# A change to a kernel

A Trainium2 kernel in raw Bass. Each change is traced through the code before it is run; then its result is given, and at the end why.

## The inputs

From the reference program:

~~~python
kernel_name = 'mk_sandwich_d1_jaxref_r8_35c113'
~~~

The reference program's inputs, by name, type and shape:

~~~text
L0_attn_x: float32 [2, 1024, 128]
L0_attn_Wq: float32 [128, 128]
L0_attn_bq: float32 [128]
L0_attn_Wk: float32 [128, 128]
L0_attn_bk: float32 [128]
L0_attn_Wv: float32 [128, 128]
L0_attn_bv: float32 [128]
L0_attn_Wo: float32 [128, 128]
L0_attn_bo: float32 [128]
L0_ffn_Wqkv: float32 [6, 128, 3072]
L0_ffn_q_scale: float32 [6, 64]
L0_ffn_k_scale: float32 [6, 64]
L0_ffn_Wo: float32 [6, 1024, 128]
L0_ffn_ln_g: float32 [6, 128]
L0_ffn_ln_b: float32 [6, 128]
L0_ffn_W1: float32 [6, 128, 682]
L0_ffn_b1: float32 [6, 682]
L0_ffn_W2: float32 [6, 341, 128]
L0_ffn_b2: float32 [6, 128]
~~~

## The kernel

This version passes the check below. Parts that the changes do not touch are left out, as marked.

~~~python
import concourse.bass as bass
from concourse import mybir
from concourse.alu_op_type import AluOpType as ALU
from contextlib import ExitStack
F32 = mybir.dt.float32
BF16 = mybir.dt.bfloat16
ACT = mybir.ActivationFunctionType
AX = mybir.AxisListType
P = 128
B, N = 2, 1024
TOK = B * N
TILES = TOK // P
TPB = TILES // B
CH = 512
CHUNKS = TOK // CH
CPB = CHUNKS // B
DEPTH, HEADS, HD, WIN = 6, 16, 64, 32
INNER = HEADS * HD
PAIRS = HEADS // 2
HALF = INNER // 2
FF = 341
FB = 114
FBLK = [(0, 114), (114, 114), (228, 113)]
NW = P // WIN
LA_HD = 8
LA_EPS, LN_EPS, L2_EPS = 1e-6, 1e-5, 1e-12
LN_PRE = 3 * CHUNKS
LN_FIN = LN_PRE + CHUNKS * DEPTH
def tcol(t):
    return t * P + t // TPB + 1
def ccol(c):
    return c * CH + c // CPB + 1
def program(nc, x, Wq, bq, Wk, bk, Wv, bv, Wo, bo, Wqkv, q_scale, k_scale, Wo6, ln_g, ln_b,
            W1, b1, W2, b2, c_mats, c_rot, c_mask, out):
    ctx = ExitStack()
    with ctx:
        def sb(name, shape, dt=F32):
            return ctx.enter_context(nc.sbuf_tensor(name, shape, dt))
        def sem(name):
            return ctx.enter_context(nc.semaphore(name))
        seeded = []
        def cnt(name):
            seeded.append(sem(name))
            return seeded[-1]
        def cnt2(name):
            return [cnt(f"{name}{i}") for i in range(2)]
        mats = sb("mats", [P, 4, P])
        ident, centre, blocks, ones_m = (mats[:, i, :] for i in range(4))
        ident_b = sb("ident_b", [P, P], BF16)
        mask_f = sb("mask_f", [P, 2, HD])
        mask = sb("mask", [P, TILES, HD], BF16)
        keep = sb("keep", [P, TILES])
        minus_half = sb("minus_half", [P, HEADS])
        rot_base = sb("rot_base", [P, TPB, 2, P])
        rot_tab = sb("rot_tab", [P, TPB, 2, P])
        scales = sb("scales", [P, 2, P])
        x1 = sb("x1", [P, TOK])
        xin = sb("xin", [P, TOK + B + 2])
        xmid = sb("xmid", [P, TOK + B + 2])
# ... lines 60 to 68 left out
        xs = sb("xs", [P, 2, P])
        xsv = sb("xsv", [P, 2, P])
        sq = sb("sq", [P, 2, 2 * HALF])
        rotA = sb("rotA", [P, 2, 2 * HALF])
        rotB = sb("rotB", [P, 2, 2 * HALF])
        nsq = sb("nsq", [P, 2, HEADS])
        nrm = sb("nrm", [P, 2, HEADS])
        rinv = sb("rinv", [P, 2, HEADS])
        rq = sb("rq", [P, 2, HEADS])
        qT = sb("qT", [P, PAIRS, P])
        kT = sb("kT", [P, PAIRS, WIN + P])
        V = sb("V", [P, 2, INNER])
        prob = sb("prob", [P, HEADS, 2 * WIN])
        mx = sb("mx", [P, HEADS])
        ssum = sb("ssum", [P, HEADS])
        rsum = sb("rsum", [P, HEADS])
        PT = sb("PT", [P, HEADS, P])
        PTp = sb("PTp", [P, HEADS, WIN])
        oT = sb("oT", [P, PAIRS, P])
        ln_sqb = sb("ln_sqb", [P, CH])
        ln_xcb = sb("ln_xcb", [P, CH])
        ln_ve = sb("ln_ve", [P, 4])
        ln_r = sb("ln_r", [P, 4])
# ... lines 92 to 95 left out
        ps = ctx.enter_context(nc.psum_tensor("ps", [P, 8, CH], F32))
# ... lines 97 to 119 left out
        ln_cen, ln_sq, ln_var, ln_eps, ln_pow, ln_bc, ln_mul, ln_out = map(
            cnt, ["ln_cen", "ln_sq", "ln_var", "ln_eps", "ln_pow", "ln_bc", "ln_mul", "ln_out"])
# ... lines 122 to 124 left out
            cnt, ["la_sum", "la_bd", "la_num", "la_den", "la_rden", "la_att", "la_y", "la_ysb", "la_x1"])
        tab_done = cnt("tab_done")
        xs_done, xsv_done = cnt("xs_done"), cnt("xsv_done")
        qk_done, sq_done, prod_done, nsq_done = map(cnt2, ["qk_done", "sq_done", "prod_done", "nsq_done"])
        add_done, kmul_done, r_done = map(cnt2, ["add_done", "kmul_done", "r_done"])
        pool_own = cnt("pool_own")
        nrm_done = cnt2("nrm_done")
        tq_done, tq_evac, tk_done, tk_evac = map(cnt2, ["tq_done", "tq_evac", "tk_done", "tk_evac"])
        kprev = cnt2("kprev")
        v_done, v_evac, av_done, o_evac = map(cnt2, ["v_done", "v_evac", "av_done", "o_evac"])
        s_done, scaled, mx_done, sub_done, exp_done, sum_done, rs_done, norm_done, pt_done, y_done, xmid_done = map(
            cnt, ["s_done", "scaled", "mx_done", "sub_done", "exp_done", "sum_done", "rs_done", "norm_done",
                  "pt_done", "y_done", "xmid_done"])
# ... lines 138 to 142 left out
        def _(sp):
# ... lines 144 to 161 left out
            with sp.Fori(0, DEPTH) as l:
# ... lines 163 to 165 left out
                for qk, s in ((0, q_scale), (1, k_scale)):
# ... lines 167 to 170 left out
                    sp.dma_start(scales[:, 1, o + 32:o + 64], row[0:32].partition_broadcast(P)).then_inc(s_wattn, 16)
                sp.wait_ge(y_done, l * TILES + 1)
                sp.dma_start(wo[:], Wo6[bass.ds(l, 1), :, :].rearrange("a (k p) n -> (a p) k n", p=P)).then_inc(s_wattn, 16)
                sp.wait_ge(xout_done, l * CHUNKS + 1)
                sp.dma_start(w1[:], W1[bass.ds(l, 1), :, :].rearrange("a p n -> (a p) n")).then_inc(s_wffn, 16)
                w2l = W2[bass.ds(l, 1), :, :].rearrange("a k n -> (a k) n")
                b1l = b1[bass.ds(l, 1), :].rearrange("a n -> (a n)")
                sp.dma_start(w2[:, 0:2, :], w2l[0:228, :].rearrange("(m k) n -> k m n", m=2)).then_inc(s_wffn, 16)
                sp.dma_start(w2[0:113, 2, :], w2l[228:341, :]).then_inc(s_wffn, 16)
                for dst, o in ((b1a, 0), (b1g, FF)):
                    sp.dma_start(dst[:, 0:2], b1l[o:o + 228].rearrange("(m k) -> k m", m=2),
                                 allow_slow_non_contiguous=True).then_inc(s_wffn, 16)
                    sp.dma_start(dst[0:113, 2:3], b1l[o + 228:o + 341].rearrange("(k a) -> k a", a=1)).then_inc(s_wffn, 16)
                for dst, src in ((lng, ln_g), (lnb, ln_b), (b2c, b2)):
                    sp.dma_start(dst[:], src[bass.ds(l, 1), :].rearrange("a (p q) -> (a p) q", q=1)).then_inc(s_wffn, 16)
            sp.sem_inc(s_out, 16)
            outr = out.rearrange("b (c i p) f -> (b c) p i f", i=4, p=P)
            with sp.Fori(0, CHUNKS) as c:
                sp.wait_ge(fin_copied, c + 2)
                sp.dma_start(outr[bass.ds(c, 1), :, :, :].rearrange("a p i f -> (a p) i f"), ost).then_inc(s_out, 16)
            sp.wait_ge(s_out, 16 * CHUNKS + 16)
        N_WATTN, N_WFFN = 8 * 16, 10 * 16
        @block.gpsimd
        def _(pool):
            gp = nc.gpsimd
            own = [0]
            gp.memset(minus_half[:], -0.5).then_inc(init_p, 1)
            gp.memset(PT[:], 0.0).then_inc(init_p, 1)
            gp.memset(kT[:], 0.0).then_inc(init_p, 1)
            gp.memset(V[:], 0.0).then_inc(init_p, 1)
            pool.wait_ge(init_p, 4)
            def ln(n):
                pool.wait_ge(ln_eps, n + 2)
                gp.tensor_tensor(ln_r[:], ln_ve[:], minus_half[:, 0:4], ALU.pow).then_inc(ln_pow, 1)
            with pool.Fori(0, B) as b:
                for cc in range(CPB):
                    c = b * CPB + cc
                    ln(b * 6 + cc)
                    pool.wait_ge(la_qexp, c + 2)
                    gp.tensor_tensor(phiQ[:, cc, :], relu_t, min_t, ALU.add).then_inc(la_phiq, 1)
                    pool.wait_ge(la_kexp, c + 2)
                    gp.tensor_tensor(phiK, relu_t, min_t, ALU.add).then_inc(la_phik, 1)
                for cc in range(CPB):
                    ln(b * 6 + 2 + 2 * cc)
                    ln(b * 6 + 3 + 2 * cc)
            def unit(l, t, p, h):
                pool.wait_ge(prod_done[h], l * TILES + t + 2)
                gp.tensor_tensor(rotA[:, h, :], rotA[:, h, :], rotB[:, h, :], ALU.add).then_inc(add_done[h], 1)
                pool.wait_ge(nsq_done[h], l * TILES + t + 2)
                gp.tensor_tensor(rinv[:, h, :], nsq[:, h, :], minus_half[:], ALU.pow).then_inc(pool_own, 1)
                pool.wait_ge(pool_own, (l * TILES + t) * 2 + h + 2)
                kk = rotA[:, h, HALF:].rearrange("p (a d) -> p a d", d=HD)
                gp.tensor_tensor(kk, kk, rinv[:, h, 8:16].unsqueeze(2).broadcast_to([P, 8, HD]),
                                 ALU.mult).then_inc(kmul_done[h], 1)
                gp.tensor_scalar(rq[:, p, 8 * h:8 * h + 8], rinv[:, h, 0:8], 8.0, None, ALU.mult).then_inc(r_done[h], 1)
            def slot(l, t, p, qk, mid, av):
                if qk:
                    unit(l, t, p, 0)
                if av:
                    pool.wait_ge(rs_done, l * TILES + t)
                    gp.tensor_tensor(prob[:], prob[:], rsum[:].unsqueeze(2).broadcast_to([P, HEADS, 2 * WIN]),
                                     ALU.mult).then_inc(norm_done, 1)
                if qk:
                    unit(l, t, p, 1)
                if mid:
                    pool.wait_ge(mx_done, l * TILES + t + 1)
                    gp.tensor_tensor(prob[:], prob[:], mx[:].unsqueeze(2).broadcast_to([P, HEADS, 2 * WIN]),
                                     ALU.subtract).then_inc(sub_done, 1)
            with pool.Fori(0, DEPTH) as l:
                pool.wait_ge(s_wattn, l * N_WATTN + N_WATTN)
                if True:
                    pool.wait_ge(s_const, 48)
                pool.wait_ge(prod_done[1], l * TILES + 1)
                for part in range(2):
                    ins = gp.tensor_tensor(rot_tab[:, :, part, :], rot_base[:, :, part, :],
                                           scales[:, part, :].unsqueeze(1).broadcast_to([P, TPB, P]), ALU.mult)
                ins.then_inc(tab_done, 1)
                slot(l, 0, 0, True, False, False)
                slot(l, 1, 1, True, True, False)
# ... lines 250 to 259 left out
        def _(act):
            ac = nc.scalar
            def ln(n):
                act.wait_ge(ln_cen, n + 2)
                act.wait_ge(ln_out, n + 1)
                ac.activation(ln_xcb[:], ps[:, 0, :], ACT.Copy)
                ac.activation(ln_sqb[:], ps[:, 0, :], ACT.Square).then_inc(ln_sq, 1)
            act.wait_ge(s_bias, 64)
            with act.Fori(0, B) as b:
                for cc in range(CPB):
# ... lines 270 to 274 left out
                    ac.activation(relu_t, ps[:, 4, :], ACT.Relu, bias=bq_c)
                    ac.activation(min_t, min_t, ACT.Exp).then_inc(la_qexp, 1)
                    act.wait_ge(la_phiq, c + 2)
                    act.wait_ge(la_kb, c + 2)
                    ac.activation(relu_t, kz, ACT.Relu)
                    act.wait_ge(la_kmin, c + 2)
                    ac.activation(min_t, min_t, ACT.Exp).then_inc(la_kexp, 1)
                for cc in range(CPB):
                    c = b * CPB + cc
                    act.wait_ge(la_y, c + 2)
                    act.wait_ge(ln_cen, b * 6 + 2 + 2 * cc + 1)
                    ac.activation(ysb, ps[:, 5, :], ACT.Identity, bias=bo_c).then_inc(la_ysb, 1)
                    ln(b * 6 + 2 + 2 * cc)
                    ln(b * 6 + 3 + 2 * cc)
            def sq_unit(l, t, h):
                act.wait_ge(qk_done[h], l * TILES + t + 2)
                act.wait_ge(nsq_done[h], l * TILES + t + 1)
                ac.activation(sq[:, h, :], ps[:, 0:2, :].rearrange("p a n -> p (a n)"), ACT.Square).then_inc(sq_done[h], 1)
            def evac_tq(l, t, h):
                act.wait_ge(tq_done[h], l * TILES + t + 2)
                act.wait_ge(s_done, l * TILES + t + 1)
                ac.activation(qT[:, 4 * h:4 * h + 4, :], ps[:, 3, :].rearrange("p (a n) -> p a n", a=4),
                              ACT.Copy).then_inc(tq_evac[h], 1)
            def evac_tk(l, t, h):
                ac.activation(kT[:, 4 * h:4 * h + 4, 0:WIN], kT[:, 4 * h:4 * h + 4, P:P + WIN], ACT.Copy,
                              scale=keep[:, bass.ds(t, 1)]).then_inc(kprev[h], 1)
                act.wait_ge(kprev[h], l * TILES + t + 2)
                act.wait_ge(tk_done[h], l * TILES + t + 2)
                ac.activation(kT[:, 4 * h:4 * h + 4, WIN:], ps[:, 3, :].rearrange("p (a n) -> p a n", a=4),
                              ACT.Copy).then_inc(tk_evac[h], 1)
            def evac_v(l, t, p, h):
                act.wait_ge(v_done[h], l * TILES + t + 2)
                act.wait_ge(av_done[1], l * TILES + t + 1)
                ac.activation(V[:, p, h * HALF:(h + 1) * HALF], ps[:, 2, :], ACT.Copy).then_inc(v_evac[h], 1)
            def evac_o(l, t, h):
                act.wait_ge(av_done[h], l * TILES + t + 2)
                act.wait_ge(y_done, l * TILES + t + 1)
                ac.activation(oT[:, 4 * h:4 * h + 4, :], ps[:, 6 + h, :].rearrange("p (a n) -> p a n", a=4),
                              ACT.Copy).then_inc(o_evac[h], 1)
            def slot(l, t, p, qk, mid, av):
                if av:
                    act.wait_ge(sub_done, l * TILES + t)
                    ac.activation(prob[:], prob[:], ACT.Exp).then_inc(exp_done, 1)
                if qk:
                    sq_unit(l, t, 0)
                if mid:
                    evac_tq(l, t - 1, 1)
                if av:
                    evac_v(l, t - 2, p, 0)
                if mid:
                    evac_tk(l, t - 1, 1)
                if av:
                    evac_v(l, t - 2, p, 1)
                if qk:
                    sq_unit(l, t, 1)
                    evac_tq(l, t, 0)
                if av:
                    evac_o(l, t - 2, 0)
                if qk:
                    evac_tk(l, t, 0)
                if av:
                    evac_o(l, t - 2, 1)
            act.wait_ge(init_p, 4)
# ... lines 338 to 361 left out
        def _(dve):
# ... lines 363 to 373 left out
            def ln_a(n):
                dve.wait_ge(ln_var, n + 2)
                ve.tensor_scalar(ln_ve[:], ps[:, 1, 0:4], LN_EPS, None, ALU.add).then_inc(ln_eps, 1)
            def ln_b(n, dst, affine=False):
                dve.wait_ge(ln_bc, n + 2)
                if not affine:
                    ve.tensor_tensor(dst, ps[:, 2, :], ln_xcb[:], ALU.mult).then_inc(ln_out, 1)
                else:
                    ve.tensor_tensor(dst, ps[:, 2, :], ln_xcb[:], ALU.mult).then_inc(ln_mul, 1)
                    dve.wait_ge(ln_mul, n - LN_PRE + 2)
                    ve.tensor_scalar(dst, dst, lng[:], lnb[:], ALU.mult, ALU.add).then_inc(ln_out, 1)
# ... lines 385 to 388 left out
            with dve.Fori(0, B) as b:
                for cc in range(CPB):
# ... lines 391 to 406 left out
                    dve.wait_ge(la_phiq, c + 2)
                    ve.tensor_scalar(min_t, kz, 0.0, None, ALU.min).then_inc(la_kmin, 1)
                dve.wait_ge(la_sum, b + 2)
                ve.tensor_tensor(KVbd, ps[:, 7, 0:P], blocks, ALU.mult)
                ve.tensor_scalar(Zbd, blocks, ps[:, 7, P:P + 1], None, ALU.mult).then_inc(la_bd, 1)
                for cc in range(CPB):
                    c = b * CPB + cc
                    dve.wait_ge(la_den, c + 2)
                    ve.tensor_scalar(rden, ps[:, 4, :], LA_EPS, None, ALU.add).then_inc(la_rden, 1)
                    dve.wait_ge(la_rden, 2 * c + 2)
                    ve.reciprocal(rden, rden).then_inc(la_rden, 1)
                    dve.wait_ge(la_rden, 2 * c + 3)
                    ve.tensor_tensor(att, ps[:, 3, :], rden, ALU.mult).then_inc(la_att, 1)
                    n = b * 6 + 2 + 2 * cc
                    ln_a(n)
                    ln_b(n, xn[:, 1, :])
                    dve.wait_ge(ln_out, n + 2)
                    ve.tensor_tensor(x1[:, bass.ds(c * CH, CH)], x1[:, bass.ds(c * CH, CH)], xn[:, 1, :],
                                     ALU.add).then_inc(la_x1, 1)
                    ln_a(n + 1)
                    ln_b(n + 1, xin[:, bass.ds(ccol(c), CH)])
            def shift(dst, src, col, width):
                ve.tensor_copy(dst[0:64, :], src[0:64, bass.ds(col, width)])
                return ve.tensor_copy(dst[64:P, :], src[64:P, bass.ds(col - 1, width)])
            def products(l, t, h):
                dve.wait_ge(sq_done[h], l * TILES + t + 2)
                dve.wait_ge(tk_done[h], l * TILES + t + 1)
                tt = t % TPB
                tab = rot_tab[:, bass.ds(tt, 1), :, :].rearrange("p a s n -> p (a s) n")
                qk = ps[:, 0:2, :].rearrange("p a (h d) -> p a h d", d=HD)
                ve.tensor_tensor(rotA[:, h, :].rearrange("p (a h d) -> p a h d", a=2, d=HD), qk,
                                 tab[:, 0, :].rearrange("p (a d) -> p a d", a=2).unsqueeze(2).broadcast_to([P, 2, 8, HD]),
                                 ALU.mult)
                swapped = ps[:, 0:2, :].rearrange("p a (h x f) -> p (a h) x f", x=2, f=32)[:, :, ::-1, :]
                ve.tensor_tensor(rotB[:, h, :].rearrange("p (a h d) -> p a h d", a=2, d=HD), swapped,
                                 tab[:, 1, :].rearrange("p (a d) -> p a d", a=2).unsqueeze(2).broadcast_to([P, 2, 8, HD]),
                                 ALU.mult).then_inc(prod_done[h], 1)
                ve.tensor_reduce(nrm[:, h, :], sq[:, h, :].rearrange("p (a d) -> p a d", d=HD), AX.X,
                                 ALU.add).then_inc(nrm_done[h], 1)
                dve.wait_ge(nrm_done[h], l * TILES + t + 2)
                dve.wait_ge(r_done[h], l * TILES + t + 1)
                ve.tensor_scalar(nsq[:, h, :], nrm[:, h, :], L2_EPS * L2_EPS, None, ALU.max).then_inc(nsq_done[h], 1)
            def slot(l, t, p, qk, mid, av, more):
                if qk:
                    products(l, t, 0)
                if av:
                    dve.wait_ge(exp_done, l * TILES + t)
                    ve.tensor_reduce(ssum[:], prob[:], AX.X, ALU.add).then_inc(sum_done, 1)
                    dve.wait_ge(sum_done, l * TILES + t)
                    ve.reciprocal(rsum[:], ssum[:]).then_inc(rs_done, 1)
                if qk:
                    products(l, t, 1)
                if more:
                    dve.wait_ge(qk_done[1], l * TILES + t + 1)
                    shift(xs[:, 1 - p, :], xin, tcol(t + 1), P).then_inc(xs_done, 1)
                if mid:
                    if not (isinstance(t, int) and t < 3):
                        dve.wait_ge(v_done[1], l * TILES + t - 1)
                    shift(xsv[:, 1 - p, :], xin, tcol(t - 1), P).then_inc(xsv_done, 1)
                if av:
                    dve.wait_ge(norm_done, l * TILES + t)
                    dve.wait_ge(av_done[1], l * TILES + t - 1)
                    for w in range(NW):
                        q0 = WIN * w
                        ve.transpose(PT[q0:q0 + WIN, :, q0:q0 + WIN], prob[q0:q0 + WIN, :, WIN:])
                        if w:
                            last = ve.transpose(PT[q0 - WIN:q0, :, q0:q0 + WIN], prob[q0:q0 + WIN, :, 0:WIN])
                        else:
                            ve.transpose(PTp[P - WIN:P, :, :], prob[0:WIN, :, 0:WIN])
                    last.then_inc(pt_done, 1)
                if mid:
                    dve.wait_ge(s_done, l * TILES + t + 1)
                    dve.wait_ge(r_done[1], l * TILES + t + 1)
                    if av:
                        dve.wait_ge(pt_done, l * TILES + t)
                    ve.tensor_tensor(prob[:].rearrange("p (e a) n -> p e a n", e=2),
                                     ps[:, 4:6, :].rearrange("p e (a n) -> p e a n", n=2 * WIN),
                                     rq[:, 1 - p, :].rearrange("p (a e) -> p e a", e=2).unsqueeze(3)
                                     .broadcast_to([P, 2, PAIRS, 2 * WIN]), ALU.mult).then_inc(scaled, 1)
                    dve.wait_ge(scaled, l * TILES + t + 1)
                    ve.tensor_reduce(mx[:], prob[:], AX.X, ALU.max).then_inc(mx_done, 1)
                if av:
                    dve.wait_ge(y_done, l * TILES + t)
                    col = tcol(t - 2)
                    ve.tensor_tensor(xmid[:, bass.ds(col, P)], ps[:, 2, 0:P], xin[:, bass.ds(col, P)],
                                     ALU.add).then_inc(xmid_done, 1)
            with dve.Fori(0, DEPTH) as l:
                dve.wait_ge(xout_done, l * CHUNKS + 1)
                dve.wait_ge(ln_out, LN_PRE + l * CHUNKS + 1)
                dve.wait_ge(tab_done, l + 2)
                shift(xs[:, 0, :], xin, tcol(0), P).then_inc(xs_done, 1)
                slot(l, 0, 0, True, False, False, True)
                slot(l, 1, 1, True, True, False, True)
                with dve.Fori(0, TILES // 2 - 2) as j:
# ... lines 501 to 506 left out
                dve.wait_ge(s_wffn, l * N_WFFN + N_WFFN)
                dve.wait_ge(xmid_done, l * TILES + TILES + 1)
                n = LN_PRE + l * CHUNKS
                shift(xsf, xmid, ccol(0), CH).then_inc(xsf_done, 1)
                ln_a(n)
                ln_b(n, xn[:, 0, :], True)
                for c in range(CHUNKS):
                    more = c + 1 < CHUNKS
                    if more:
                        dve.wait_ge(ln_cen, n + c + 2)
                        shift(xsf, xmid, ccol(c + 1), CH).then_inc(xsf_done, 1)
                    for m, (_, fb) in enumerate(FBLK):
                        k = 3 * c + m
# ... lines 520 to 522 left out
                        ve.scalar_tensor_tensor(hm[0:fb, m, :], ps[0:fb, 3 + k % 2, :], b1a[0:fb, m:m + 1],
                                                gl[0:fb, k % 2, :], ALU.add, ALU.mult).then_inc(hm_done, 1)
                        if more and m == 0:
                            ln_a(n + c + 1)
# ... lines 527 to 542 left out
        def _(pe):
            te = nc.tensor
            def mm(o, lhsT, rhs, start=True, stop=True, **kw):
                return te.matmul(o, lhsT, rhs, start=start, stop=stop, **kw)
            def tr(o, i):
                return te.matmul(o, i, ident, start=True, stop=True, is_transpose=True)
            def ln_a(n, src):
                mm(ps[:, 0, :], centre, src).then_inc(ln_cen, 1)
            def ln_b(n):
                pe.wait_ge(ln_sq, n + 2)
                for i in range(4):
                    ins = mm(ps[:, 1, i:i + 1], ln_sqb[:, i * P:(i + 1) * P], ones_m[:, 0:1])
                ins.then_inc(ln_var, 1)
            def ln_c(n):
                pe.wait_ge(ln_pow, n + 2)
                pe.wait_ge(ln_out, n + 1)
                for i in range(4):
                    ins = tr(ps[:, 2, i * P:(i + 1) * P], ln_r[:, i:i + 1].broadcast_to([P, P]))
                ins.then_inc(ln_bc, 1)
# ... lines 562 to 567 left out
            with pe.Fori(0, B) as b:
# ... lines 569 to 593 left out
                for cc in range(CPB):
                    c = b * CPB + cc
                    n = b * 6 + 2 + 2 * cc
                    pe.wait_ge(la_att, c + 1)
                    mm(ps[:, 3, :], KVbd, phiQ[:, cc, :]).then_inc(la_num, 1)
                    mm(ps[:, 4, :], Zbd, phiQ[:, cc, :]).then_inc(la_den, 1)
                    pe.wait_ge(la_att, c + 2)
                    mm(ps[:, 5, :], wT[:, 3, :], att).then_inc(la_y, 1)
                    pe.wait_ge(la_ysb, c + 2)
                    ln_a(n, ysb)
# ... lines 604 to 608 left out
                    ln_c(n + 1)
            def qk(l, t, p, h):
                if h == 0:
                    pe.wait_ge(xs_done, l * TILES + t + 2)
                pe.wait_ge(prod_done[1 - h], l * TILES + t + h + 1)
                pe.wait_ge(sq_done[1 - h], l * TILES + t + h + 1)
                for a in range(2):
                    o = a * INNER + h * HALF
                    ins = mm(ps[:, a, :], xs[:, p, :], wqkv[:, o:o + HALF])
                ins.then_inc(qk_done[h], 1)
            def tq(l, t, h):
                pe.wait_ge(add_done[h], l * TILES + t + 2)
                pe.wait_ge(tk_evac[1 - h], l * TILES + t + h + 1)
                for i in range(4):
                    ins = tr(ps[:, 3, i * P:(i + 1) * P], rotA[:, h, i * P:(i + 1) * P])
                ins.then_inc(tq_done[h], 1)
            def tk(l, t, h):
                pe.wait_ge(kmul_done[h], l * TILES + t + 2)
                pe.wait_ge(tq_evac[h], l * TILES + t + 2)
                for i in range(4):
                    ins = tr(ps[:, 3, i * P:(i + 1) * P], rotA[:, h, HALF + i * P:HALF + (i + 1) * P])
                ins.then_inc(tk_done[h], 1)
            def v(l, t, p, h):
                if h == 0:
                    pe.wait_ge(xsv_done, l * TILES + t + 2)
                    pe.wait_ge(xmid_done, l * TILES + t + 1)
                else:
                    pe.wait_ge(v_evac[0], l * TILES + t + 2)
                o = 2 * INNER + h * HALF
                mm(ps[:, 2, :], xsv[:, p, :], wqkv[:, o:o + HALF]).then_inc(v_done[h], 1)
            def scores(l, t):
                pe.wait_ge(tk_evac[1], l * TILES + t + 2)
                pe.wait_ge(scaled, l * TILES + t + 1)
                for e in range(2):
                    mm(ps[:, 4 + e, :], ident_b[:], mask[:, bass.ds(t, 1), :].broadcast_to([P, PAIRS, 2 * WIN]),
                       stop=False, skip_group_check=True)
                for a in range(PAIRS):
                    for w in range(NW):
                        for e in range(2):
                            last = a == PAIRS - 1 and w == NW - 1 and e == 1
                            ins = mm(ps[WIN * w:WIN * w + WIN, 4 + e, a * 64:a * 64 + 64],
                                     qT[64 * e:64 * e + 64, a, WIN * w:WIN * w + WIN],
                                     kT[64 * e:64 * e + 64, a, WIN * w:WIN * w + 2 * WIN],
                                     start=False, stop=True, skip_group_check=True)
                ins.then_inc(s_done, 1)
            def av(l, t, p, h):
                pe.wait_ge(v_evac[1], l * TILES + t + 2)
                pe.wait_ge(o_evac[h], l * TILES + t + 1)
                pe.wait_ge(pt_done, l * TILES + t + 2)
                for i in range(4):
                    for e in range(2):
                        a = 4 * h + i
                        o = (2 * a + e) * HD
                        dst = ps[64 * e:64 * e + 64, 6 + h, i * P:(i + 1) * P]
                        mm(dst, V[:, p, o:o + HD], PT[:, e * PAIRS + a, :], stop=False, skip_group_check=True)
                        ins = mm(dst[:, 0:WIN], V[P - WIN:P, 1 - p, o:o + HD], PTp[P - WIN:P, e * PAIRS + a, :],
                                 start=False, skip_group_check=True)
                ins.then_inc(av_done[h], 1)
            def project(l, t):
                pe.wait_ge(o_evac[0], l * TILES + t + 2)
                pe.wait_ge(o_evac[1], l * TILES + t + 2)
                for a in range(PAIRS):
                    ins = mm(ps[:, 2, 0:P], wo[:, a, :], oT[:, a, :], start=(a == 0), stop=(a == PAIRS - 1))
                ins.then_inc(y_done, 1)
            def slot(l, t, p, has_qk, mid, has_av):
                if has_qk:
                    qk(l, t, p, 0)
                if mid:
                    tq(l, t - 1, 1)
                if has_av:
                    v(l, t - 2, p, 0)
                if mid:
                    tk(l, t - 1, 1)
                if has_av:
                    v(l, t - 2, p, 1)
                if has_qk:
                    qk(l, t, p, 1)
                if mid:
                    scores(l, t - 1)
                if has_qk:
                    tq(l, t, 0)
                if has_av:
                    av(l, t - 2, p, 0)
                if has_qk:
                    tk(l, t, 0)
                if has_av:
                    av(l, t - 2, p, 1)
                    project(l, t - 2)
            pe.wait_ge(init_v, 4)
# ... lines 698 to 745 left out
_INS = ['L0_attn_x', 'L0_attn_Wq', 'L0_attn_bq', 'L0_attn_Wk', 'L0_attn_bk', 'L0_attn_Wv', 'L0_attn_bv',
# ... lines 747 to 771 left out
def kernel(**inputs):
# ... lines 773 to 779 left out
    for name, a in given.items():
        arrays[f"in_{name}"] = a
        args.append(nc.dram_tensor(f"in_{name}", a.shape, mybir.dt.from_np(a.dtype), kind="ExternalInput").ap())
    o = nc.dram_tensor("out_0", (B, N, P), F32, kind="ExternalOutput").ap()
# ... lines 784 to 787 left out
~~~

## The check

Each version is built for the chip and then run in the instruction-level simulator with its race detector on. The run must end, and the outputs must be finite and agree with the reference within bounds. A version can fail by a data race, a semaphore race, a deadlock, NaN or inf, wrong values, a read of memory that it has not written, or a refusal by the build. The simulator fills memory that was never written with NaN and refuses most reads of bytes that still belong to an earlier tile. The race detector takes semaphore waits and drains, with what follows from them, as order. Queue order serves between TensorE's matmuls and transposes, except in the row-tile case below; on another engine it does not order a compute instruction's write after an earlier compute instruction's read, whatever the distance. It also counts as data races, when nothing orders them, two engines on one PSUM bank and 32-partition quadrant, reads included; two matmuls from different row tiles of one tiling mode into one bank and quadrant; and two Pool instructions in which different Q7 cores both read or both write the same 16 partitions, the cores being counted from each operand's start partition. A wait on an engine's compute instruction covers its earlier compute instructions. Most reads of SBUF or PSUM bytes last written under another tensor's name are refused, padding included.

## Change 1, to the kernel above

~~~diff
--- before.py
+++ after.py
@@ -4,6 +4,7 @@
 from contextlib import ExitStack
 F32 = mybir.dt.float32
 BF16 = mybir.dt.bfloat16
+I32 = mybir.dt.int32
 ACT = mybir.ActivationFunctionType
 AX = mybir.AxisListType
 P = 128
@@ -24,6 +25,7 @@
 NW = P // WIN
 LA_HD = 8
 LA_EPS, LN_EPS, L2_EPS = 1e-6, 1e-5, 1e-12
+RSQRT_BITS = 1597463007.0
 LN_PRE = 3 * CHUNKS
 LN_FIN = LN_PRE + CHUNKS * DEPTH
 def tcol(t):
@@ -50,7 +52,10 @@
         mask_f = sb("mask_f", [P, 2, HD])
         mask = sb("mask", [P, TILES, HD], BF16)
         keep = sb("keep", [P, TILES])
-        minus_half = sb("minus_half", [P, HEADS])
+        minus_half = sb("minus_half", [P, 2, HEADS])
+        one_half = sb("one_half", [P, 2, HEADS])
+        newt_z = sb("newt_z", [P, 2, HEADS])
+        newt_u = sb("newt_u", [P, 2, HEADS])
         rot_base = sb("rot_base", [P, TPB, 2, P])
         rot_tab = sb("rot_tab", [P, TPB, 2, P])
         scales = sb("scales", [P, 2, P])
@@ -74,7 +79,7 @@
         nsq = sb("nsq", [P, 2, HEADS])
         nrm = sb("nrm", [P, 2, HEADS])
         rinv = sb("rinv", [P, 2, HEADS])
-        rq = sb("rq", [P, 2, HEADS])
+        rq = sb("rq", [P, 2, 2, 8])
         qT = sb("qT", [P, PAIRS, P])
         kT = sb("kT", [P, PAIRS, WIN + P])
         V = sb("V", [P, 2, INNER])
@@ -83,7 +88,7 @@
         ssum = sb("ssum", [P, HEADS])
         rsum = sb("rsum", [P, HEADS])
         PT = sb("PT", [P, HEADS, P])
-        PTp = sb("PTp", [P, HEADS, WIN])
+        PTp = sb("PTp", [P, HEADS, 2 * WIN])
         oT = sb("oT", [P, PAIRS, P])
         ln_sqb = sb("ln_sqb", [P, CH])
         ln_xcb = sb("ln_xcb", [P, CH])
@@ -125,9 +130,10 @@
             cnt, ["la_sum", "la_bd", "la_num", "la_den", "la_rden", "la_att", "la_y", "la_ysb", "la_x1"])
         tab_done = cnt("tab_done")
         xs_done, xsv_done = cnt("xs_done"), cnt("xsv_done")
-        qk_done, sq_done, prod_done, nsq_done = map(cnt2, ["qk_done", "sq_done", "prod_done", "nsq_done"])
-        add_done, kmul_done, r_done = map(cnt2, ["add_done", "kmul_done", "r_done"])
-        pool_own = cnt("pool_own")
+        qk_done, sq_done, prod_done = map(cnt2, ["qk_done", "sq_done", "prod_done"])
+        nsq_done = cnt("nsq_done")
+        add_done = cnt2("add_done")
+        kmul_done, r_done, guess_done, newton, newton2 = map(cnt, ["kmul_done", "r_done", "guess_done", "newton", "newton2"])
         nrm_done = cnt2("nrm_done")
         tq_done, tq_evac, tk_done, tk_evac = map(cnt2, ["tq_done", "tq_evac", "tk_done", "tk_evac"])
         kprev = cnt2("kprev")
@@ -195,13 +201,15 @@
             gp = nc.gpsimd
             own = [0]
             gp.memset(minus_half[:], -0.5).then_inc(init_p, 1)
+            gp.memset(one_half[:], 1.5)
+            gp.memset(PTp[:], 0.0)
             gp.memset(PT[:], 0.0).then_inc(init_p, 1)
             gp.memset(kT[:], 0.0).then_inc(init_p, 1)
             gp.memset(V[:], 0.0).then_inc(init_p, 1)
             pool.wait_ge(init_p, 4)
             def ln(n):
                 pool.wait_ge(ln_eps, n + 2)
-                gp.tensor_tensor(ln_r[:], ln_ve[:], minus_half[:, 0:4], ALU.pow).then_inc(ln_pow, 1)
+                gp.tensor_tensor(ln_r[:], ln_ve[:], minus_half[:, 0, 0:4], ALU.pow).then_inc(ln_pow, 1)
             with pool.Fori(0, B) as b:
                 for cc in range(CPB):
                     c = b * CPB + cc
@@ -213,29 +221,47 @@
                 for cc in range(CPB):
                     ln(b * 6 + 2 + 2 * cc)
                     ln(b * 6 + 3 + 2 * cc)
-            def unit(l, t, p, h):
+            def add(l, t, h):
                 pool.wait_ge(prod_done[h], l * TILES + t + 2)
                 gp.tensor_tensor(rotA[:, h, :], rotA[:, h, :], rotB[:, h, :], ALU.add).then_inc(add_done[h], 1)
-                pool.wait_ge(nsq_done[h], l * TILES + t + 2)
-                gp.tensor_tensor(rinv[:, h, :], nsq[:, h, :], minus_half[:], ALU.pow).then_inc(pool_own, 1)
-                pool.wait_ge(pool_own, (l * TILES + t) * 2 + h + 2)
-                kk = rotA[:, h, HALF:].rearrange("p (a d) -> p a d", d=HD)
-                gp.tensor_tensor(kk, kk, rinv[:, h, 8:16].unsqueeze(2).broadcast_to([P, 8, HD]),
-                                 ALU.mult).then_inc(kmul_done[h], 1)
-                gp.tensor_scalar(rq[:, p, 8 * h:8 * h + 8], rinv[:, h, 0:8], 8.0, None, ALU.mult).then_inc(r_done[h], 1)
+            def norms(l, t, p):
+                pool.wait_ge(guess_done, l * TILES + t + 2)
+                done = (l * TILES + t) * 12 + 1
+                for it in range(3):
+                    if it:
+                        pool.wait_ge(newton, done + 4 * it)
+                    gp.tensor_tensor(newt_z[:], rinv[:], rinv[:], ALU.mult).then_inc(newton, 1)
+                    pool.wait_ge(newton, done + 4 * it + 1)
+                    gp.tensor_tensor(newt_u[:], newt_z[:], nsq[:], ALU.mult).then_inc(newton, 1)
+                    pool.wait_ge(newton, done + 4 * it + 2)
+                    gp.tensor_tensor(newt_z[:], newt_u[:], minus_half[:], ALU.mult).then_inc(newton, 1)
+                    pool.wait_ge(newton, done + 4 * it + 3)
+                    gp.tensor_tensor(newt_z[:], newt_z[:], one_half[:], ALU.add).then_inc(newton2, 1)
+                    pool.wait_ge(newton2, (l * TILES + t) * 3 + it + 2)
+                    gp.tensor_tensor(rinv[:], newt_z[:], rinv[:], ALU.mult).then_inc(newton, 1)
+                pool.wait_ge(newton, done + 12)
+                kk = rotA[:, :, HALF:].rearrange("p h (a d) -> p h a d", d=HD)
+                gp.tensor_tensor(kk, kk, rinv[:, :, 8:16].unsqueeze(3).broadcast_to([P, 2, 8, HD]),
+                                 ALU.mult).then_inc(kmul_done, 1)
+                gp.tensor_scalar(rq[:, p, :, :], rinv[:, :, 0:8], 8.0, None, ALU.mult).then_inc(r_done, 1)
+            def normalise(l, t):
+                pool.wait_ge(rs_done, l * TILES + t + 2)
+                gp.tensor_tensor(prob[:], prob[:], rsum[:].unsqueeze(2).broadcast_to([P, HEADS, 2 * WIN]),
+                                 ALU.mult).then_inc(norm_done, 1)
+            def less_max(l, t):
+                pool.wait_ge(mx_done, l * TILES + t + 2)
+                gp.tensor_tensor(prob[:], prob[:], mx[:].unsqueeze(2).broadcast_to([P, HEADS, 2 * WIN]),
+                                 ALU.subtract).then_inc(sub_done, 1)
             def slot(l, t, p, qk, mid, av):
+                if av:
+                    normalise(l, t - 2)
                 if qk:
-                    unit(l, t, p, 0)
-                if av:
-                    pool.wait_ge(rs_done, l * TILES + t)
-                    gp.tensor_tensor(prob[:], prob[:], rsum[:].unsqueeze(2).broadcast_to([P, HEADS, 2 * WIN]),
-                                     ALU.mult).then_inc(norm_done, 1)
+                    add(l, t, 0)
+                if mid:
+                    less_max(l, t - 1)
                 if qk:
-                    unit(l, t, p, 1)
-                if mid:
-                    pool.wait_ge(mx_done, l * TILES + t + 1)
-                    gp.tensor_tensor(prob[:], prob[:], mx[:].unsqueeze(2).broadcast_to([P, HEADS, 2 * WIN]),
-                                     ALU.subtract).then_inc(sub_done, 1)
+                    add(l, t, 1)
+                    norms(l, t, p)
             with pool.Fori(0, DEPTH) as l:
                 pool.wait_ge(s_wattn, l * N_WATTN + N_WATTN)
                 if True:
@@ -288,7 +314,7 @@
                     ln(b * 6 + 3 + 2 * cc)
             def sq_unit(l, t, h):
                 act.wait_ge(qk_done[h], l * TILES + t + 2)
-                act.wait_ge(nsq_done[h], l * TILES + t + 1)
+                act.wait_ge(nrm_done[h], l * TILES + t + 1)
                 ac.activation(sq[:, h, :], ps[:, 0:2, :].rearrange("p a n -> p (a n)"), ACT.Square).then_inc(sq_done[h], 1)
             def evac_tq(l, t, h):
                 act.wait_ge(tq_done[h], l * TILES + t + 2)
@@ -311,27 +337,30 @@
                 act.wait_ge(y_done, l * TILES + t + 1)
                 ac.activation(oT[:, 4 * h:4 * h + 4, :], ps[:, 6 + h, :].rearrange("p (a n) -> p a n", a=4),
                               ACT.Copy).then_inc(o_evac[h], 1)
+            def exps(l, t):
+                act.wait_ge(sub_done, l * TILES + t + 2)
+                ac.activation(prob[:], prob[:], ACT.Exp).then_inc(exp_done, 1)
             def slot(l, t, p, qk, mid, av):
-                if av:
-                    act.wait_ge(sub_done, l * TILES + t)
-                    ac.activation(prob[:], prob[:], ACT.Exp).then_inc(exp_done, 1)
                 if qk:
                     sq_unit(l, t, 0)
                 if mid:
+                    evac_tq(l, t - 1, 0)
+                if av:
+                    evac_v(l, t - 2, p, 0)
+                if mid:
                     evac_tq(l, t - 1, 1)
                 if av:
-                    evac_v(l, t - 2, p, 0)
+                    evac_v(l, t - 2, p, 1)
+                if mid:
+                    evac_tk(l, t - 1, 0)
+                if qk:
+                    sq_unit(l, t, 1)
                 if mid:
                     evac_tk(l, t - 1, 1)
                 if av:
-                    evac_v(l, t - 2, p, 1)
-                if qk:
-                    sq_unit(l, t, 1)
-                    evac_tq(l, t, 0)
-                if av:
                     evac_o(l, t - 2, 0)
-                if qk:
-                    evac_tk(l, t, 0)
+                if mid:
+                    exps(l, t - 1)
                 if av:
                     evac_o(l, t - 2, 1)
             act.wait_ge(init_p, 4)
@@ -431,8 +460,7 @@
             def products(l, t, h):
                 dve.wait_ge(sq_done[h], l * TILES + t + 2)
                 dve.wait_ge(tk_done[h], l * TILES + t + 1)
-                tt = t % TPB
-                tab = rot_tab[:, bass.ds(tt, 1), :, :].rearrange("p a s n -> p (a s) n")
+                tab = rot_tab[:, bass.ds(t % TPB, 1), :, :].rearrange("p a s n -> p (a s) n")
                 qk = ps[:, 0:2, :].rearrange("p a (h d) -> p a h d", d=HD)
                 ve.tensor_tensor(rotA[:, h, :].rearrange("p (a h d) -> p a h d", a=2, d=HD), qk,
                                  tab[:, 0, :].rearrange("p (a d) -> p a d", a=2).unsqueeze(2).broadcast_to([P, 2, 8, HD]),
@@ -443,58 +471,72 @@
                                  ALU.mult).then_inc(prod_done[h], 1)
                 ve.tensor_reduce(nrm[:, h, :], sq[:, h, :].rearrange("p (a d) -> p a d", d=HD), AX.X,
                                  ALU.add).then_inc(nrm_done[h], 1)
-                dve.wait_ge(nrm_done[h], l * TILES + t + 2)
-                dve.wait_ge(r_done[h], l * TILES + t + 1)
-                ve.tensor_scalar(nsq[:, h, :], nrm[:, h, :], L2_EPS * L2_EPS, None, ALU.max).then_inc(nsq_done[h], 1)
+            def guess(l, t):
+                dve.wait_ge(nrm_done[1], l * TILES + t + 2)
+                dve.wait_ge(r_done, l * TILES + t + 1)
+                ve.tensor_scalar(nsq[:], nrm[:], L2_EPS * L2_EPS, None, ALU.max).then_inc(nsq_done, 1)
+                dve.wait_ge(nsq_done, l * TILES + t + 2)
+                ve.tensor_scalar(rinv[:].bitcast(I32), nsq[:].bitcast(I32), -0.5, RSQRT_BITS,
+                                 ALU.mult, ALU.add).then_inc(guess_done, 1)
+            def sums(l, t):
+                dve.wait_ge(exp_done, l * TILES + t + 2)
+                ve.tensor_reduce(ssum[:], prob[:], AX.X, ALU.add).then_inc(sum_done, 1)
+                dve.wait_ge(sum_done, l * TILES + t + 2)
+                ve.reciprocal(rsum[:], ssum[:]).then_inc(rs_done, 1)
+            def build_xs(l, t, p):
+                dve.wait_ge(qk_done[1], l * TILES + t)
+                shift(xs[:, p, :], xin, tcol(t), P).then_inc(xs_done, 1)
+            def build_xsv(l, t, p):
+                if not (isinstance(t, int) and t < 2):
+                    dve.wait_ge(v_done[1], l * TILES + t)
+                shift(xsv[:, p, :], xin, tcol(t), P).then_inc(xsv_done, 1)
+            def spread(l, t):
+                dve.wait_ge(norm_done, l * TILES + t + 2)
+                dve.wait_ge(av_done[1], l * TILES + t + 1)
+                for w in range(NW):
+                    q0 = WIN * w
+                    ve.transpose(PT[q0:q0 + WIN, :, q0:q0 + WIN], prob[q0:q0 + WIN, :, WIN:])
+                    if w:
+                        last = ve.transpose(PT[q0 - WIN:q0, :, q0:q0 + WIN], prob[q0:q0 + WIN, :, 0:WIN])
+                    else:
+                        ve.transpose(PTp[P - WIN:P, :, 0:WIN], prob[0:WIN, :, 0:WIN])
+                last.then_inc(pt_done, 1)
+            def scale_and_max(l, t, p):
+                dve.wait_ge(s_done, l * TILES + t + 2)
+                dve.wait_ge(r_done, l * TILES + t + 2)
+                ve.tensor_tensor(prob[:].rearrange("p (e a) n -> p e a n", e=2),
+                                 ps[:, 4:6, :].rearrange("p e (a n) -> p e a n", n=2 * WIN),
+                                 rq[:, p, :, :].rearrange("p h (a e) -> p e (h a)", e=2).unsqueeze(3)
+                                 .broadcast_to([P, 2, PAIRS, 2 * WIN]), ALU.mult).then_inc(scaled, 1)
+                dve.wait_ge(scaled, l * TILES + t + 2)
+                ve.tensor_reduce(mx[:], prob[:], AX.X, ALU.max).then_inc(mx_done, 1)
+            def residual(l, t):
+                dve.wait_ge(y_done, l * TILES + t + 2)
+                col = tcol(t)
+                ve.tensor_tensor(xmid[:, bass.ds(col, P)], ps[:, 2, 0:P], xin[:, bass.ds(col, P)],
+                                 ALU.add).then_inc(xmid_done, 1)
             def slot(l, t, p, qk, mid, av, more):
                 if qk:
                     products(l, t, 0)
                 if av:
-                    dve.wait_ge(exp_done, l * TILES + t)
-                    ve.tensor_reduce(ssum[:], prob[:], AX.X, ALU.add).then_inc(sum_done, 1)
-                    dve.wait_ge(sum_done, l * TILES + t)
-                    ve.reciprocal(rsum[:], ssum[:]).then_inc(rs_done, 1)
+                    spread(l, t - 2)
+                if mid:
+                    scale_and_max(l, t - 1, 1 - p)
                 if qk:
                     products(l, t, 1)
+                    guess(l, t)
                 if more:
-                    dve.wait_ge(qk_done[1], l * TILES + t + 1)
-                    shift(xs[:, 1 - p, :], xin, tcol(t + 1), P).then_inc(xs_done, 1)
-                if mid:
-                    if not (isinstance(t, int) and t < 3):
-                        dve.wait_ge(v_done[1], l * TILES + t - 1)
-                    shift(xsv[:, 1 - p, :], xin, tcol(t - 1), P).then_inc(xsv_done, 1)
+                    build_xs(l, t + 1, 1 - p)
+                if mid:
+                    build_xsv(l, t - 1, 1 - p)
+                    sums(l, t - 1)
                 if av:
-                    dve.wait_ge(norm_done, l * TILES + t)
-                    dve.wait_ge(av_done[1], l * TILES + t - 1)
-                    for w in range(NW):
-                        q0 = WIN * w
-                        ve.transpose(PT[q0:q0 + WIN, :, q0:q0 + WIN], prob[q0:q0 + WIN, :, WIN:])
-                        if w:
-                            last = ve.transpose(PT[q0 - WIN:q0, :, q0:q0 + WIN], prob[q0:q0 + WIN, :, 0:WIN])
-                        else:
-                            ve.transpose(PTp[P - WIN:P, :, :], prob[0:WIN, :, 0:WIN])
-                    last.then_inc(pt_done, 1)
-                if mid:
-                    dve.wait_ge(s_done, l * TILES + t + 1)
-                    dve.wait_ge(r_done[1], l * TILES + t + 1)
-                    if av:
-                        dve.wait_ge(pt_done, l * TILES + t)
-                    ve.tensor_tensor(prob[:].rearrange("p (e a) n -> p e a n", e=2),
-                                     ps[:, 4:6, :].rearrange("p e (a n) -> p e a n", n=2 * WIN),
-                                     rq[:, 1 - p, :].rearrange("p (a e) -> p e a", e=2).unsqueeze(3)
-                                     .broadcast_to([P, 2, PAIRS, 2 * WIN]), ALU.mult).then_inc(scaled, 1)
-                    dve.wait_ge(scaled, l * TILES + t + 1)
-                    ve.tensor_reduce(mx[:], prob[:], AX.X, ALU.max).then_inc(mx_done, 1)
-                if av:
-                    dve.wait_ge(y_done, l * TILES + t)
-                    col = tcol(t - 2)
-                    ve.tensor_tensor(xmid[:, bass.ds(col, P)], ps[:, 2, 0:P], xin[:, bass.ds(col, P)],
-                                     ALU.add).then_inc(xmid_done, 1)
+                    residual(l, t - 2)
             with dve.Fori(0, DEPTH) as l:
                 dve.wait_ge(xout_done, l * CHUNKS + 1)
                 dve.wait_ge(ln_out, LN_PRE + l * CHUNKS + 1)
                 dve.wait_ge(tab_done, l + 2)
-                shift(xs[:, 0, :], xin, tcol(0), P).then_inc(xs_done, 1)
+                build_xs(l, 0, 0)
                 slot(l, 0, 0, True, False, False, True)
                 slot(l, 1, 1, True, True, False, True)
                 with dve.Fori(0, TILES // 2 - 2) as j:
@@ -618,13 +660,19 @@
                 ins.then_inc(qk_done[h], 1)
             def tq(l, t, h):
                 pe.wait_ge(add_done[h], l * TILES + t + 2)
-                pe.wait_ge(tk_evac[1 - h], l * TILES + t + h + 1)
+                if h:
+                    pe.wait_ge(tq_evac[0], l * TILES + t + 2)
+                else:
+                    pe.wait_ge(tk_evac[1], l * TILES + t + 1)
                 for i in range(4):
                     ins = tr(ps[:, 3, i * P:(i + 1) * P], rotA[:, h, i * P:(i + 1) * P])
                 ins.then_inc(tq_done[h], 1)
             def tk(l, t, h):
-                pe.wait_ge(kmul_done[h], l * TILES + t + 2)
-                pe.wait_ge(tq_evac[h], l * TILES + t + 2)
+                pe.wait_ge(kmul_done, l * TILES + t + 2)
+                if h:
+                    pe.wait_ge(tk_evac[0], l * TILES + t + 2)
+                else:
+                    pe.wait_ge(tq_evac[1], l * TILES + t + 2)
                 for i in range(4):
                     ins = tr(ps[:, 3, i * P:(i + 1) * P], rotA[:, h, HALF + i * P:HALF + (i + 1) * P])
                 ins.then_inc(tk_done[h], 1)
@@ -659,10 +707,14 @@
                     for e in range(2):
                         a = 4 * h + i
                         o = (2 * a + e) * HD
-                        dst = ps[64 * e:64 * e + 64, 6 + h, i * P:(i + 1) * P]
-                        mm(dst, V[:, p, o:o + HD], PT[:, e * PAIRS + a, :], stop=False, skip_group_check=True)
-                        ins = mm(dst[:, 0:WIN], V[P - WIN:P, 1 - p, o:o + HD], PTp[P - WIN:P, e * PAIRS + a, :],
-                                 start=False, skip_group_check=True)
+                        mm(ps[64 * e:64 * e + 64, 6 + h, i * P:(i + 1) * P], V[:, p, o:o + HD],
+                           PT[:, e * PAIRS + a, :], start=(i == 0), skip_group_check=True)
+                for i in range(4):
+                    for e in range(2):
+                        a = 4 * h + i
+                        o = (2 * a + e) * HD
+                        ins = mm(ps[64 * e:64 * e + 64, 6 + h, i * P:i * P + 2 * WIN], V[P - WIN:P, 1 - p, o:o + HD],
+                                 PTp[P - WIN:P, e * PAIRS + a, :], start=False, skip_group_check=True)
                 ins.then_inc(av_done[h], 1)
             def project(l, t):
                 pe.wait_ge(o_evac[0], l * TILES + t + 2)
@@ -674,24 +726,22 @@
                 if has_qk:
                     qk(l, t, p, 0)
                 if mid:
+                    tq(l, t - 1, 0)
+                if has_av:
+                    v(l, t - 2, p, 0)
+                if mid:
                     tq(l, t - 1, 1)
                 if has_av:
-                    v(l, t - 2, p, 0)
-                if mid:
-                    tk(l, t - 1, 1)
-                if has_av:
                     v(l, t - 2, p, 1)
+                if mid:
+                    tk(l, t - 1, 0)
                 if has_qk:
                     qk(l, t, p, 1)
                 if mid:
+                    tk(l, t - 1, 1)
                     scores(l, t - 1)
-                if has_qk:
-                    tq(l, t, 0)
                 if has_av:
                     av(l, t - 2, p, 0)
-                if has_qk:
-                    tk(l, t, 0)
-                if has_av:
                     av(l, t - 2, p, 1)
                     project(l, t - 2)
             pe.wait_ge(init_v, 4)
~~~

### Trace

1. The diff in order.
- Constants: `I32`, `RSQRT_BITS`.
- Buffers: `minus_half` becomes [P,2,HEADS]; `one_half`, `newt_z`, `newt_u` are new; `rq` becomes [P,2,2,8]; `PTp` becomes [P,HEADS,64].
- Semaphores: `nsq_done`, `kmul_done`, `r_done` become single; `guess_done`, `newton`, `newton2` are new; `pool_own` goes.
- Pool: memsets of `one_half` and `PTp`; `unit` splits into `add` and `norms`; the slot becomes normalise(t-2), add(t,0), less_max(t-1), add(t,1), norms(t).
- ACT: `sq_unit` waits on `nrm_done`; `exps(t-1)` moves late; evacuations of tile t-1 are reordered.
- DVE: `guess` added; the slot becomes products(t,0), spread(t-2), scale_and_max(t-1), products(t,1), guess, build_xs, build_xsv, sums, residual.
- PE: `tq`/`tk` waits change; `av` has two loops; slot order changes.

2. Do the new constants reach their readers? The `one_half` and `PTp` memsets have no increment, but `gp.memset(PT[:], 0.0).then_inc(init_p, 1)` follows on Pool, and `pool.wait_ge(init_p, 4)` covers earlier instructions. PE reads `PTp` after `pt_done`, which follows `norm_done` from Pool. Columns 32 to 63 are therefore zeros written under that name. Closed.

3. Newton counts. `newton` is seeded with 1 and rises 4 per iteration, 12 per tile. For tile 0, `done`=1: the waits are 2, 3, 4, then `newton2`>=2, then 5 at it=1, and 13 at the end. For tile 1, `done`=13 and `newton2` waits 5, 6, 7 against a seed of 1 plus 3 before it. Both agree. Rewriting `newt_z` in the next tile follows the wait for `done + 12`. The kk multiply reads `rotA` after the same wait, which covers both adds.

4. Is the seed numerically sound? The Vector engine converts integer operands to fp32, per the Trainium skill's page on VectorE. -0.5*bits + 1597463007 stays positive for nsq>=1e-24, with rounding of about a hundred bit units. A first error near 3.4% falls to about 2e-3, 5e-6 and then fp32 level in three iterations. u*(-0.5)+1.5 is the right factor. Fine.

5. `nsq`, `nrm`, `rinv` reuse. `guess(t)` waits `nrm_done[1]` >= t+2, which covers both halves, and `r_done` >= t+1, the previous tile's last Pool read. Products(t,0) rewrites `nrm[:,0]` after `tk_done[0]` of tile t-1, which follows `kmul_done` and so `guess_done` of t-1. `sq` is rewritten after `nrm_done[h]` of t-1. Ordered.

6. `rq` indexing. Head 8h+2a+e is read as e, (h a), with strides h=8 and a=2; 4*2=8 makes the merge regular, the same order as before. Pool rewrites slot p for t+2 only after `guess_done` of t+2, issued after scale_and_max(t) whose `scaled` wait precedes it. Ordered.

7. PSUM bits in `av`. The matmuls at i=0, e=0 and e=1 use start, clearing quadrants 0-1 and 2-3 of bank 6+h. i=1..3 find clear bits and overwrite. The second loop adds over columns i*128..i*128+63, whose bits are set; columns 32..63 receive zeros. The Trainium skill's PSUM page states that behaviour. The K=128 and K=32 pairing into one region already existed with the same operand partitions, and the second loop uses row 96 only. No fault shows.

8. Bank 3. tq0 waits `tk_evac[1]` of the previous tile, tq1 waits `tq_evac[0]`, tk0 waits `tq_evac[1]`, tk1 waits `tk_evac[0]`. Each write follows the preceding evacuation.

9. Deadlock, middle slot t=8. PE qk(8,0) uses slot 7 results. products(8,0) needs tk(7,0), which needs kmul(7) from slot 7 and tq_evac[1](7); between them v(6,0) and v(6,1) need evac_v(6,0), and ACT reaches it after sq(8,0) and evac_tq(7,0). qk(8,1) needs prod_done[0](8). scores(7) needs evac_tk(7,1), after sq(8,1). DVE then passes scale_and_max(7), Pool less_max(7), ACT evac_o(6,0) with `pt_done` already given, exps(7), DVE sums(7), evac_o(6,1), project(6), residual(6). No cycle. For t=0 and t=1 the missing parts only remove waits. Calls in the tail are left out.

10. `prob` across tiles. Slot t has `spread(l, t - 2)`, which reads all of it through `ve.transpose(PT[...], prob[q0:q0 + WIN, :, WIN:])` and companions. `scale_and_max(l, t - 1, 1 - p)` follows, whose `ve.tensor_tensor(prob[:]...)` writes the whole buffer. The old code had `if av: dve.wait_ge(pt_done, l * TILES + t)` before that write; it is gone. Do the remaining waits carry this order?

11. Slot 2 of layer 0: spread(0) raises `pt_done` to 2. scale_and_max(1) waits `s_done` >= 3 and `r_done` >= 3. `s_done`=3 comes from PE scores(0,1), placed before av(0,0) in PE's slot; `pt_done` is waited only in `av`. scores(1) waits `tk_evac[1]` >= 3 and `scaled` >= 2. `tk_evac[1]` comes from ACT after sq(2,1), which waits `qk_done[1]` and, through qk(2,1), `prod_done[0]` of tile 2, a DVE instruction before the spread. ACT's evac_v(0) waits only `v_done` and `av_done[1]` >= 1, the seed. `r_done`=3 comes from Pool norms(1) in slot 1, before spread(0). No path contains a transpose of spread(0).

12. Does DVE queue order serve? Under the check it does not order a compute instruction's write after an earlier compute instruction's read on this engine, at any distance. No drain is printed between the two. `pt_done` is the only increment on those transposes, so this read and write of `prob` partitions 0..127 stay unordered. The same pair recurs in each slot with both mid and av.

13. Other `prob` pairs: exps follows `sub_done`, sums follows `exp_done`, normalise follows `rs_done`, spread follows `norm_done`. Those close. Buffer growth is a little over 2 KiB per partition; the total cannot be formed from the printed lines.

14. Weighing. Counts, numerics, PSUM bits and slot order hold. The write of `prob` in scale_and_max(1) against the transposes of spread(0) is unordered on every schedule, as its former wait was dropped. The forecast is a data race on `prob`, first met in slot 2 of layer 0. What remains uncertain is a build refusal in unseen builder checks.

Verdict before the run: it fails with a data race (chance of passing: 6 in 100).

### Result

The version failed with a data race.

~~~text
RaceCondition: Single-core race (core 0)
WRITE(prob) without proper synchronization with prior op READ(prob) which is DVE instruction #105, but this WRITE is only synchronized with DVE instructions through #103.
Prior Instruction I-1382 : DVE StreamTranspose wait:S[av_done1]>=R[DVE_tmp_1379] out=[dt.float32@PT_set:[[2048, 32], [128, 16], [1, 32]]] in=[dt.float32@prob_set+32:[[1024, 32], [64, 16], [1, 32]]] 
Current Instruction I-1398 : DVE TensorTensor wait:S[r_done]>=R[DVE_tmp_1394] out=[dt.float32@prob_set:[[1024, 128], [1, 1024]]] in=[dt.float32@ps_set+2048:[[4096, 128], [1, 1024]], dt.float32@rq_set+16:[[32, 128], [1, 2], [2, 8], [0, 64]]] op=AluOpType.mult  update:S[scaled]++1
~~~

## Trying a fix

Steps 10 to 12 found it. READ #105, `I-1382` at `prob_set+32`, is spread's first transpose; WRITE `I-1398` is the following scale_and_max, covered only through #103. A `pt_done` wait ending `spread` restores the missing order for every caller.

~~~diff
--- before.py
+++ after.py
@@ -502,4 +502,5 @@
                         ve.transpose(PTp[P - WIN:P, :, 0:WIN], prob[0:WIN, :, 0:WIN])
                 last.then_inc(pt_done, 1)
+                dve.wait_ge(pt_done, l * TILES + t + 2)
             def scale_and_max(l, t, p):
                 dve.wait_ge(s_done, l * TILES + t + 2)
~~~

`pt_done` starts at 1 and rises once per tile, so after `spread(l, t)` it holds `l * TILES + t + 2`. The last transpose covers the earlier ones, and the write of `prob` then follows all of them. The wait needs only DVE instructions already issued, so it adds no cycle and no space. A fault hidden behind this one, in the left-out tail or in values, is the remaining risk; the printed counts show none. Chance of passing: 88 in 100.

The patched version passed the check.

The run confirms that the added wait removes the reported race and that no second fault shows in the simulator; the patched version was not run on a chip. The patch cures the fault: the write of `prob` now follows the transposes. In a slot without `mid`, `residual` already waits `y_done`, which follows `pt_done`. The printed code shows no other place to mend.

## Why change 1 failed

The deciding rule is the check's: queue order on an engine other than TensorE does not order a compute instruction's write after an earlier compute instruction's read, whatever the distance. Before the change, `if av: dve.wait_ge(pt_done, l * TILES + t)` protected the write of `prob`.

Harm on a chip is not settled: the Trainium skill's VectorE page measures stale same-engine reads after writes, which is the other direction.

The trace in hindsight. The forecast was right, and steps 10 to 12 decided it by following the remaining waits of `scale_and_max` back and finding no transpose on the path. The buffer growth is 2496 bytes per partition. Step 9 left the tail calls aside, as their lines are left out. It is also wrong in saying that `v(6,0)` needs `evac_v(6,0)`: only `v(6,1)` waits for `v_evac[0]`, and `evac_v(6,0)` itself waits for `v(6,0)`; its finding of no cycle stands. The pass of the patched version bears out, for the simulator, what the trace found on the seed's accuracy, the PSUM bits in `av` and the slot order, and it rules out the build refusal that step 14 left open.

To carry over. When a slot body is split into helpers and reordered, list the waits each rewritten block held and check that each write to a buffer is still ordered after the earlier reads of it, those on the same queue included unless the engine is TensorE. A wait on the readers' semaphore, here `pt_done` for `prob`, or a wait that follows from it will do; where the reads are compute instructions on the writing engine, as here, an explicit drain between them and the write will do too.
